# A change to a kernel

A Trainium2 kernel in raw Bass. Each change is traced through the code before it is run; then its result is given, and at the end why.

## The inputs

From the reference program:

~~~python
kernel_name = 'mk_conv_preact_d2_conv_nchw512_33f758'
_drawn_inputs = setup_inputs
def setup_inputs(seed: int = 0):
    np.random.seed(seed)
    _w = jnp.asarray
    def _rec_inputs():
        import jax
        import jax.numpy as jnp
        _gk = jax.random.key(seed)
        x = -0.000125 + 0.9999 * jax.random.normal(jax.random.fold_in(_gk, 1), (16, 512, 64, 64), jnp.float32)
        return x
    x = _rec_inputs()
    def _L0_conv_setup():
        import jax, jax.numpy as jnp
        import numpy as np
        KERNEL_SIZE = 5
        EPS = 1e-06
        def spatial_descriptor(x, k):
            b, c, h, w = x.shape
            p = k // 2
            xp = jnp.pad(x, ((0, 0), (0, 0), (p, p), (p, p)))
            corrs = [jnp.sum(x * jax.lax.dynamic_slice(xp, (0, 0, di, dj), (b, c, h, w)), axis=1) for di in range(k) for dj in range(k)]
            return jnp.stack(corrs, axis=1)
        key = jax.random.key(seed)
        k1, k2 = jax.random.split(key)
        b, c, h, w = (16, 512, 64, 64)
        hidden = 512
        input_dim = c + KERNEL_SIZE * KERNEL_SIZE
        x = jax.random.normal(k1, (b, c, h, w), dtype=jnp.float32)
        W = jax.random.normal(k2, (hidden, input_dim), dtype=jnp.float32) * (1.0 / np.sqrt(input_dim))
        bias = jnp.zeros((hidden,), dtype=jnp.float32)
        return {'x': x, 'W': W, 'bias': bias}
    _L0_conv_all = _L0_conv_setup()
    _L0_conv_in = {k: v for k, v in _L0_conv_all.items() if k in ('W', 'bias', )}
    del _L0_conv_all
    def _L1_conv_setup():
        import jax, jax.numpy as jnp
        import numpy as np
        KERNELS = (1, 3, 5, 7, 9, 11, 13)
        def _maxpool_same(x, k):
            if k == 1:
                return x
            return jax.lax.reduce_window(x, -jnp.inf, jax.lax.max, window_dimensions=(1, 1, k, k), window_strides=(1, 1, 1, 1), padding='SAME')
        key = jax.random.key(seed)
        k_x, k_w1, k_b1, k_w2, k_b2 = jax.random.split(key, 5)
        b, c, h, w = (8, 512, 64, 64)
        c16 = c // 16
        x = jax.random.normal(k_x, (b, c, h, w), dtype=jnp.float32)
        w1 = jax.random.normal(k_w1, (c16, c), dtype=jnp.float32) * (1.0 / np.sqrt(c))
        b1 = jax.random.normal(k_b1, (c16,), dtype=jnp.float32) * 0.1
        w2 = jax.random.normal(k_w2, (c, c16), dtype=jnp.float32) * (1.0 / np.sqrt(c16))
        b2 = jax.random.uniform(k_b2, (c,), dtype=jnp.float32, minval=0.0, maxval=6.0)
        return {'x': x, 'w1': w1, 'b1': b1, 'w2': w2, 'b2': b2}
    _L1_conv_all = _L1_conv_setup()
    _L1_conv_in = {k: v for k, v in _L1_conv_all.items() if k in ('w1', 'b1', 'w2', 'b2', )}
    del _L1_conv_all
    return {
        "x": x,
        "L0_conv_W": _L0_conv_in["W"],
        "L0_conv_bias": _L0_conv_in["bias"],
        "L1_conv_w1": _L1_conv_in["w1"],
        "L1_conv_b1": _L1_conv_in["b1"],
        "L1_conv_w2": _L1_conv_in["w2"],
        "L1_conv_b2": _L1_conv_in["b2"],
    }
def setup_inputs(seed=0):
    import zlib
    import numpy as np
    out = dict(_drawn_inputs(seed))
    spreads = {'L0_conv_bias': (0.0, 0.1)}
    factors = {'L1_conv_w1': 7.04, 'L1_conv_b1': 3.854}
    for name, (base, spread) in spreads.items():
        noise = np.random.default_rng([zlib.crc32(name.encode()), seed]).standard_normal(out[name].shape)
        drawn = base * np.exp(spread * noise) if base else spread * noise
        out[name] = jnp.asarray(drawn.astype(out[name].dtype))
    for name, factor in factors.items():
        out[name] = (out[name] * factor).astype(out[name].dtype)
    return out
~~~

## The kernel

This version passes the check below. Parts that the changes do not touch are left out, as marked.

~~~python
import numpy as np
from contextlib import ExitStack
import concourse.bass as bass
from concourse import mybir
P = 128
C, H, W = 512, 64, 64
PIX = H * W
CT = C // P
ROWS = 8
CH = H // ROWS
CW = ROWS * W
NB = H // 2
PAIRS = ROWS // 2
PRING = 2 * PAIRS
AFTER, SAME, BEFORE = range(3)
KS = 5
D = KS * KS
CG = 16
HID = 32
NCLS = 6
SC = 64.0
EPS = 1e-5
EPS_D = 1e-6
RING = 4
LOWEST = -3.4028234663852886e38
PADC = 6
REC = 4
# ... lines 28 to 59 stand in the diff
    ALU, ACT, AX = mybir.AluOpType, mybir.ActivationFunctionType, mybir.AxisListType
    B = x.shape[0]
    NC = B * CT
# ... lines 63 to 69 stand in the diff
    y_dram = nc.dram_tensor("y_planes", [NPL, PIX], fp32, kind="Internal").ap()
    y_v = y_dram.rearrange("(b t p) n -> b p t n", t=CT, p=P)
    no_out = nc.dram_tensor("no_out", [NT, REC], fp32, kind="Internal").ap()
    rec_dram = nc.dram_tensor("plane_records", [NPL, REC], fp32, kind="Internal").ap()
    ctx = ExitStack()
    with ctx:
        def sem(name):
            return ctx.enter_context(nc.semaphore(name))
        def sb(name, shape, dt):
# ... lines 79 to 87 stand in the diff
        ones = cst[:, o:o + P]; o += P
        bias_sb = sb("bias_sb", [P, CT], fp32)
        epsd = sb("epsd", [P, 1], fp32)
        epsg = sb("epsg", [P, 1], fp32)
# ... lines 92 to 95 left out
        ymv = sb("ymv", [P, B * CT * 2], fp32)
# ... lines 97 to 99 left out
        gbias = sb("gbias", [P, CT], fp32)
        grstd = sb("grstd", [P, CT], fp32)
        ARENA = 50944
        arena = sb("arena", [P, ARENA], fp32)
        pos = [0]
        def take(n):
            pos[0] += n
            assert pos[0] <= ARENA
            return arena[:, pos[0] - n:pos[0]]
        take(2 * CT * PIX)
        gh = take(CT * RING * CW // 2).bitcast(fp16).rearrange("p (t n) -> p t n", t=CT)
        gl = take(CT * RING * CW // 2).bitcast(fp16).rearrange("p (t n) -> p t n", t=CT)
# ... lines 112 to 126 stand in the diff
        v = lambda n: take(n)
        pos[0] = (B - 2) % 2 * CT * PIX
        w1_sb = v(CT * HID).rearrange("p (t e) -> p t e", t=CT)
        w2_sb = v(C)
        b1_sb = v(1)
        b2_sb = v(CT)
        pos[0] = 2 * CT * PIX
        sm, sd, sa, sr, scc, sgap = (v(NC) for _ in range(6))
        score, cls, fs, fb, tmp = (v(NC) for _ in range(5))
        hid = v(B)
        onehot = v(NCLS * NC)
        incl = v(NCLS * NC)
        rank = v(NCLS * NC)
        zeros = v(NC)
# ... lines 141 to 159 left out
        hbuf_f = v((H + 2 * PADC) * W)
        hbuf = hbuf_f.rearrange("p (h w) -> p h w", w=W)
        small_f = v(2 * H * (W + 2))
        small = small_f.rearrange("p (s h w) -> p s h w", s=2, h=H)
        big = v(2 * PIX).rearrange("p (s n) -> p s n", s=2)
        half_m, half_w = v(36 * W), v(36 * W)
# ... lines 166 to 168 left out
        diag = v(2 * 3 * P).rearrange("p (s k n) -> p s k n", s=2, k=3)
        cls_i = v(NT).bitcast(i32)
        idx = v(BUFS).bitcast(i32)
        const_t = v(2)
# ... lines 173 to 179 stand in the diff
        y_stored = [sem(f"y_stored{q}") for q in range(4)]
        s_xagg = sem("s_xagg")
        s_gavg = sem("s_gavg")
        s_gsq = sem("s_gsq")
# ... lines 184 to 193 left out
        s_sq = sem("s_sq")
        s_norm = sem("s_norm")
        s_root = sem("s_root")
        s_rinv = sem("s_rinv")
# ... lines 198 to 203 stand in the diff
        s_y = sem("s_y")
        s_ymv = sem("s_ymv")
        s_yagg = sem("s_yagg")
        s_newton = sem("s_newton")
        s_issue = sem("s_issue")
        s_carry = sem("s_carry")
        s_w12 = sem("s_w12")
# ... lines 211 to 226 left out
        s_rows = sem("s_rows")
        s_own = sem("s_own")
        s_pool = sem("s_pool")
        s_diag = sem("s_diag")
# ... lines 231 to 240 stand in the diff
                end = min(2 * t + 4, H, (row // (RING * ROWS) + 1) * RING * ROWS)
                parts.append(((row - 2 * t) * W, (row % (RING * ROWS)) * W, (end - row) * W))
                row = end
            return parts
        @block.sync
        def _(sp):
            sp.dma_start(cst[:, :], consts[:, :]).then_inc(s_const, 16)
            sp.dma_start(bias_sb[:, :], bias.rearrange("(t p) -> p t", p=P),
                         allow_slow_non_contiguous=True).then_inc(s_const, 16)
            for q in range(4):
                sp.dma_start(xs_quarter(0, q), x_v[0, :, :, q * 1024:(q + 1) * 1024]).then_inc(x_loaded[q], 16)
# ... lines 252 to 308 stand in the diff
            pool.wait_ge(s_conv, B * CH * CT)
            pool.iota(plane_i.rearrange("p (n a) -> p n a", a=1), [[C, B], [P, CT]], base=0, channel_multiplier=1)\
                .then_inc(s_iota, 1)
            pool.iota(tnum_i, [[1, NT]], base=0, channel_multiplier=0).then_inc(s_iota, 1)
            pool.iota(lane_i, [[1, P]], base=0, channel_multiplier=0).then_inc(s_iota, 1)
            pool.wait_ge(s_sorted, 1)
            for q in range(4):
                pool.wait_ge(y_stored[q], 16 * B)
            pool.wait_ge(s_rec, 16)
            def class_of(t):
                return pool.value_load(cls_i[0:1, bass.ds(t, 1)], min_val=0, max_val=NCLS)
            def gather(t, b):
                pool.sem_inc(s_issue, 1)
                pool.memset(recs_in[:, b, :], 0.0)
                pool.tensor_copy(idx[:, b:b + 1], ids_i[:, bass.ds(t, 1)]).then_inc(s_idx, 1)
# ... lines 324 to 335 left out
            def scatter(t, b):
# ... lines 337 to 343 left out
                with pool.Else():
                    pool.dma_start(no_out[bass.ds(t, 1), :], bufs[0:1, b, 0:REC]).then_inc(written[b], 16)
            def step(t, u):
                if not (isinstance(t, int) and t < 2):
                    pool.wait_ge(written[(u + 2) % BUFS], ((t - 2) // BUFS + 1) * 16 if isinstance(t, int)
# ... lines 349 to 357 left out
            with pool.Fori(1, NT // BUFS - 1) as g:
# ... lines 359 to 366 left out
                pool.wait_ge(written[b], NT // BUFS * 16)
        @block.scalar
        def _(act):
# ... lines 370 to 376 stand in the diff
                    act.wait_ge(s_chunk_used, i * CH + c - RING + 1)
                for ct in range(CT):
# ... lines 379 to 389 stand in the diff
                if isinstance(n, int) and n < 2:
# ... lines 391 to 397 stand in the diff
                half = (c % 2) * PAIRS * P
                n = (PAIRS - 1) * P if c == CH - 1 else PAIRS * P
                act.activation(bq[:, AFTER, half:half + n], psum[:, BANK_N, 0:n], ACT.Copy).then_inc(s_after, 1)
            def image(i, last):
                for c in range(CH):
# ... lines 403 to 426 stand in the diff
            group_root(0)
            for c in range(3):
                normalise(0, c, first=True)
            after(0, 0)
            image(0, False)
            if B > 2:
                with act.Fori(1, B - 1) as i:
                    image(i, False)
            image(B - 1, True)
            for o in range(CT):
                conv_out(B * CH - 1, o)
            act.wait_ge(s_smm, 2)
            act.activation(sr, psum[:, 1, 0:NC], ACT.Sqrt, bias=epsg[:, :]).then_inc(s_sroot, 1)
# ... lines 440 to 457 left out
            def results(t, u):
                act.wait_ge(s_diag, t + 1)
                with act.If(class_of(t) < NCLS):
                    for b in range(8):
                        act.wait_ge(s_mix, t * 8 + b + 1)
                        act.activation(bufs[:, u, b * CW:(b + 1) * CW], psum[:, b, :], ACT.Identity,
                                       bias=const_t[:, u % 2:u % 2 + 1]).then_inc(s_res, 1)
# ... lines 465 to 495 left out
        def _(dve):
            def split_conv_weights():
                dve.wait_ge(s_const, 48)
                dve.tensor_scalar(stage_w, stage_w, SC, None, ALU.mult).then_inc(s_wsplit, 1)
                dve.wait_ge(s_wsplit, 1)
                dve.tensor_copy(wh, stage_w).then_inc(s_wsplit, 1)
                dve.wait_ge(s_wsplit, 2)
                dve.tensor_tensor(wl, stage_w, wh, ALU.subtract).then_inc(s_wsplit, 1)
            def split_descriptor_weights():
                dve.wait_ge(s_wd_in, 48)
                dve.tensor_scalar(stage_d, stage_d, SC, None, ALU.mult).then_inc(s_wsplit, 1)
                dve.wait_ge(s_wsplit, 4)
                dve.tensor_copy(wd, stage_d).then_inc(s_wsplit, 1)
                dve.wait_ge(s_wsplit, 5)
                dve.tensor_tensor(wd[32:64, :], stage_d[32:64, :], wd[32:64, :], ALU.subtract).then_inc(s_wsplit, 1)
            def x_stats(i, q, ct):
                if ct == 0:
                    dve.wait_ge(x_loaded[q], (i + 1) * 16)
                for c in (2 * q, 2 * q + 1):
                    last = dve.bn_stats(bnx[:, ct, c, :], xs(ct, c * CW, CW, i % 2))
                if q == 3 and ct == CT - 1:
                    last.then_inc(s_vchain, 1)
            def group_sums(i):
# ... lines 519 to 521 left out
                for ct in range(CT):
                    last = dve.bn_aggr(aggx[:, ct, :], bnx[:, ct, :, :].rearrange("p c s -> p (c s)"))
                last.then_inc(s_xagg, 1)
            def group_spreads(i):
                b = i * STATS_CHAIN
                dve.wait_ge(s_xagg, 2 * i + 1)
                dve.wait_ge(s_gavg, 2 * i + 1)
                dve.tensor_copy(gm[:, :], psum[:, BANK_N, 0:CT]).then_inc(s_vchain, 1)
                dve.wait_ge(s_vchain, b + 2)
                dve.tensor_tensor(gd[:, :], aggx[:, :, 0], gm[:, :], ALU.subtract).then_inc(s_vchain, 1)
                dve.wait_ge(s_vchain, b + 3)
                dve.tensor_tensor(gd[:, :], gd[:, :], gd[:, :], ALU.mult).then_inc(s_vchain, 1)
                dve.wait_ge(s_vchain, b + 4)
                dve.tensor_tensor(gd[:, :], gd[:, :], aggx[:, :, 1], ALU.add).then_inc(s_xagg, 1)
            def group_values(i):
                b = i * STATS_CHAIN
                dve.wait_ge(s_gsq, i + 1)
                dve.reciprocal(gd[:, :], grs[:, :]).then_inc(s_vchain, 1)
                dve.wait_ge(s_vchain, b + 5)
                dve.tensor_tensor(grs[:, :], gd[:, :], gd[:, :], ALU.mult).then_inc(s_vchain, 1)
                dve.wait_ge(s_vchain, b + 6)
                dve.scalar_tensor_tensor(grs[:, :], psum[:, BANK_N, CT:2 * CT], EPS, grs[:, :],
                                         ALU.add, ALU.mult).then_inc(s_vchain, 1)
                dve.wait_ge(s_vchain, b + 7)
                dve.tensor_scalar(grs[:, :], grs[:, :], -0.5 * SC, 1.5 * SC, ALU.mult, ALU.add).then_inc(s_newton, 1)
                dve.wait_ge(s_newton, 3 * i + 1)
                dve.tensor_tensor(grstd[:, :], grs[:, :], gd[:, :], ALU.mult).then_inc(s_newton, 1)
# ... lines 549 to 551 left out
            def low_parts(i, c, stats=None):
                n0 = (i * CH + c) * CT
                slot = slice((c % RING) * CW, (c % RING + 1) * CW)
                for ct in range(CT):
                    dve.wait_ge(s_gh, n0 + ct + 1)
                    dve.tensor_tensor(gl[:, ct, slot], g32[:, ct % 2, :], gh[:, ct, slot],
                                      ALU.subtract).then_inc(s_gl, 1)
                    if stats:
                        stats(ct)
            def mask(i, t):
# ... lines 562 to 564 left out
                if t + 1 < NB and before_:
                    base = bq_off + SAME * PRING * P + same
                    dst = arena[:, base:base + 2 * (PRING + 1) * P]\
                        .rearrange("p (r n) -> p r n", r=2)[:, :, 0:P]
                    dve.tensor_tensor(dst, psum[:, bank, 0:2 * P].rearrange("p (r n) -> p r n", r=2),
                                      band.unsqueeze(1).to_broadcast([P, 2, P]), ALU.mult).then_inc(s_masked, 1)
                    return
                if t + 1 < NB:
                    dve.tensor_tensor(bq[:, BEFORE, before_:before_ + P], psum[:, bank, P:2 * P], band, ALU.mult)
                dve.tensor_tensor(bq[:, SAME, same:same + P], psum[:, bank, 0:P], band, ALU.mult).then_inc(s_masked, 1)
            def residual(i, c, o):
                n = (i * CH + c) * CT + o
                y = xs(o, c * CW, CW, i % 2)
                dve.wait_ge(s_relu, n + 1)
                dve.tensor_tensor(y, y, relu[:, o % 2, :], ALU.add).then_inc(s_added, 1)
                dve.wait_ge(s_added, n + 1)
                dve.bn_stats(bny[:, o, c, :], y).then_inc(s_y, 1)
# ... lines 582 to 599 stand in the diff
                        res = [lambda o=o: residual(i, c - 1, o) for o in range(CT)]
                    elif first:
# ... lines 602 to 617 stand in the diff
                        low_parts(i, c + 3, (lambda ct: x_stats(i + 1, c, ct)) if c < 4 and not last else None)
                    elif not last:
                        low_parts(i + 1, c + 3 - CH)
# ... lines 621 to 626 stand in the diff
                dve.sem_inc(s_carry, 1)
                for ct in range(CT):
                    ins = dve.bn_aggr(aggy[:, ct, :], bny[:, ct, :, :].rearrange("p c s -> p (c s)"))
                ins.then_inc(s_yagg, 1)
                dve.wait_ge(s_yagg, i + 1)
                dve.tensor_copy(ymv[:, bass.ds(i * (2 * CT), 2 * CT)],
                                aggy[:, :, :].rearrange("p t s -> p (t s)")).then_inc(s_ymv, 1)
            def sort_planes():
# ... lines 635 to 640 left out
                dve.wait_ge(s_ymv, B)
                dve.wait_ge(s_conv, B * CH * CT)
# ... lines 643 to 655 left out
                dve.tensor_tensor(sgap, sd, sa, ALU.mult).then_inc(s_sstat, 1)
                dve.wait_ge(s_w12, 64)
# ... lines 658 to 683 left out
                dve.tensor_tensor(recs[:, :, 3], tmp, scc, ALU.mult).then_inc(s_recs, 1)
# ... lines 685 to 733 left out
                dve.wait_ge(s_placed, NC // COLS)
# ... lines 735 to 738 left out
            def pools(t, s, k):
                used = [0]
                def op(dst, a, b, wait=True, signal=s_own):
# ... lines 742 to 747 left out
                def window(src, mid, dst, r, signal=s_own):
# ... lines 749 to 765 left out
                    op(dst(1), mid(core, 0, 32), src(1 + r, 32), wait=False, signal=signal)
# ... lines 767 to 770 left out
                def rows(i, n):
# ... lines 772 to 810 left out
            dve.memset(epsd[:, :], EPS_D * SC * SC)
            dve.memset(epsg[:, :], EPS)
            for q in range(4):
                for ct in range(CT):
                    x_stats(0, q, ct)
# ... lines 816 to 818 left out
                    split_descriptor_weights()
            group_sums(0)
            group_spreads(0)
# ... lines 822 to 828 stand in the diff
                    image(i, False, False)
            image(B - 1, False, True)
            for o in range(CT):
                residual(B - 1, CH - 1, o)
            keep_stats(B - 1)
            sort_planes()
            for q in range(4):
                dve.wait_ge(y_stored[q], 16 * B)
            for side in (slice(0, PADC), slice(PADC + W, WP)):
# ... lines 838 to 841 left out
            for s in range(2):
                dve.memset(small[:, s, :, 0:W + 2:W + 1], LOWEST).then_inc(s_pads, 1)
# ... lines 844 to 850 left out
        def _(pe):
            def product(dst, w, m, k, nk):
                return pe.matmul(dst, w, m, start=(k == 0), stop=(k == nk - 1))
            def gram(i, t):
# ... lines 855 to 857 left out
                for col, ring, n in gram_parts(t):
                    for ct in range(CT):
                        sh, sl = gh[:, ct, own:own + 2 * W], gl[:, ct, own:own + 2 * W]
                        mh, ml = gh[:, ct, ring:ring + n], gl[:, ct, ring:ring + n]
                        dst = psum[:, GRAM0 + t % 2, col:col + n]
                        product(dst, sh, mh, 3 * ct, 3 * CT)
                        product(dst, sh, ml, 3 * ct + 1, 3 * CT)
                        last = product(dst, sl, mh, 3 * ct + 2, 3 * CT)
                last.then_inc(s_gram, 1)
            def conv(i, c, o):
                if not (isinstance(i, int) and i == 0 and c == 0):
                    pe.wait_ge(s_relu, (i * CH + c - 1) * CT + o + 1)
                slot = slice((c % RING) * CW, (c % RING + 1) * CW)
                for ct in range(CT):
                    h, l = wh[:, ct, o * P:(o + 1) * P], wl[:, ct, o * P:(o + 1) * P]
                    dst = psum[:, o, :]
                    pe.matmul(dst, h, gh[:, ct, slot], start=(ct == 0), stop=False)
                    pe.matmul(dst, h, gl[:, ct, slot], start=False, stop=False)
                    last = pe.matmul(dst, l, gh[:, ct, slot], start=False, stop=(ct == CT - 1))
                if o == CT - 1:
                    last.then_inc(s_chunk_used, 1)
            def picks(i, c):
# ... lines 880 to 894 stand in the diff
                if isinstance(i, int) and i == 0 and c == 0:
                    pe.wait_ge(s_vchain, STATS_CHAIN)
                else:
                    pe.wait_ge(s_root, i * CH + c)
                for t in range(PAIRS * c, min(PAIRS * (c + 1), NB - 1)):
                    last = pe.transpose(psum[:, BANK_N, (t % PAIRS) * P:(t % PAIRS + 1) * P],
                                        bq[:, BEFORE, ((t + 1) % PRING) * P:((t + 1) % PRING + 1) * P], ident)
                last.then_inc(s_turned, 1)
            def norm(i, c, last):
# ... lines 904 to 919 stand in the diff
                if not (isinstance(i, int) and i == 0):
                    pe.wait_ge(s_after, (i - 1) * CH + STATS_AT + 2)
                pe.matmul(psum[:, BANK_N, 0:CT], gavg, aggx[:, :, 0], start=True, stop=True).then_inc(s_gavg, 1)
            def group_spread(i):
                pe.wait_ge(s_xagg, 2 * i + 2)
                pe.matmul(psum[:, BANK_N, CT:2 * CT], gavg, gd[:, :], start=True, stop=True).then_inc(s_gavg, 1)
            def image(i, last):
                for c in range(CH):
# ... lines 928 to 942 stand in the diff
                        conv(i, c, convs.pop(0))
                        turn_blocks(*nxt)
                    for n, o in enumerate(convs):
                        conv(i, c, o)
                        if c == STATS_AT and not last and n == 0:
                            group_average(i + 1)
                    if c == STATS_AT and not last:
                        group_spread(i + 1)
            pe.wait_ge(s_wsplit, 6)
            group_average(0)
            group_spread(0)
            for t in range(PAIRS):
                pe.wait_ge(s_gl, (2 if t == PAIRS - 1 else 1) * CT)
                gram(0, t)
            turn_blocks(0, 0)
            image(0, False)
            if B > 2:
# ... lines 960 to 966 stand in the diff
            pe.matmul(psum[:, 0, 0:NC], gavg, sm, start=True, stop=True).then_inc(s_smm, 1)
            pe.wait_ge(s_sstat, 2)
            pe.matmul(psum[:, 1, 0:NC], gavg, tmp, start=True, stop=True).then_inc(s_smm, 1)
            pe.wait_ge(s_sstat, 3)
            pe.wait_ge(s_w12, 64)
            gap = sgap.rearrange("p (b t) -> p b t", t=CT)
            for ct in range(CT):
                last = product(psum[0:HID, 2, 0:B], w1_sb[:, ct, :], gap[:, :, ct], ct, CT)
            last.then_inc(s_smm, 1)
            pe.wait_ge(s_sstat, 4)
            for ct in range(CT):
                last = pe.matmul(psum[:, 3, ct * B:(ct + 1) * B], w2_sb[0:HID, ct * P:(ct + 1) * P], hid[0:HID, :],
                                 start=True, stop=True)
            last.then_inc(s_smm, 1)
            pe.wait_ge(s_sstat, 5)
            pe.matmul(psum[:, 4, 0:NCLS * NC], before, onehot, start=True, stop=True).then_inc(s_smm, 1)
            pe.matmul(psum[:, 5, 0:NCLS * NC], ones, onehot, start=True, stop=True).then_inc(s_smm, 1)
            def place(g, u):
                pe.wait_ge(s_at, g + 1)
                for j in range(COLS):
                    last = pe.matmul(psum[:, 6, 0:NT], at_lane[:, u, j, :], at_tile[:, u, j, :],
                                     start=isinstance(g, int) and g == 0 and j == 0, stop=True, skip_group_check=True)
                last.then_inc(s_placed, 1)
# ... lines 990 to 1009 left out
            def mix_banks(t, u, s, with_small):
                for b in range(8):
                    if not (isinstance(t, int) and t == 0):
                        pe.wait_ge(s_res, (t - 1) * 8 + b + 1)
                    dst = psum[:, b, :]
                    pe.matmul(dst, diag[:, s, 0, :], bufs[:, u, b * CW:(b + 1) * CW], start=True, stop=False)
                    if with_small:
                        pe.matmul(dst, diag[:, s, 1, :], small[:, s, b * ROWS:(b + 1) * ROWS, 1:W + 1],
                                  start=False, stop=False)
                    pe.matmul(dst, diag[:, s, 2, :], big[:, s, b * CW:(b + 1) * CW], start=False, stop=True)\
# ... lines 1020 to 1023 left out
            with pe.Fori(1, NT // BUFS) as g:
                for u in range(BUFS):
                    mix(g * BUFS + u, u)
def kernel(x, L0_conv_W, L0_conv_bias, L1_conv_w1, L1_conv_b1, L1_conv_w2, L1_conv_b2):
    import concourse.bacc as _bacc
# ... lines 1029 to 1035 stand in the diff
    arrays, args = {}, []
    for name, a in ins.items():
        a = np.ascontiguousarray(a)
        arrays[f"in_{name}"] = a
        args.append(nc.dram_tensor(f"in_{name}", a.shape, mybir.dt.from_np(a.dtype), kind="ExternalInput").ap())
    out = nc.dram_tensor("out", x.shape, mybir.dt.float32, kind="ExternalOutput").ap()
# ... lines 1042 to 1044 left out
~~~

## The check

Each version is built for the chip and then run in the instruction-level simulator with its race detector on. The run must end, and the outputs must be finite and agree with the reference within bounds. A version can fail by a data race, a semaphore race, a deadlock, NaN or inf, wrong values, a read of memory that it has not written, or a refusal by the build. The simulator fills memory that was never written with NaN and refuses most reads of bytes that still belong to an earlier tile.

## Change 1, to the kernel above

~~~diff
--- before.py
+++ after.py
@@ -28,32 +28,35 @@
 MAGIC = 1.5 * 2.0 ** 23
 BUFS = 4
 REP = 3 * 32
+QUADS = 4
+QW = CW // QUADS
 def const_arrays():
     p = np.arange(P)
-    r, w = p // W, p % W
-    q = np.arange(2 * W)
-    band = (np.abs(w[:, None] - (q % W)[None, :]) <= KS // 2).astype(np.float32)
-    pick = np.zeros((P, 3, 2, REP), np.float32)
+    k, r, j = p // 16, p // 8 % 2, p % 8
+    w = 8 * j + k
+    band = (np.abs(w[:, None] - w[None, :]) <= KS // 2).astype(np.float32)
+    pick = np.zeros((P, 3, 2, QUADS, 32), np.float32)
     for role in range(3):
         for e in range(2):
-            di = r + 2 * (1 - role) - e
-            ok = np.abs(di) <= KS // 2
-            for rep in range(3):
-                pick[p[ok], role, e, (32 * rep + (di + 2) * KS + w % KS)[ok]] = 1.0
-    ssum = np.zeros((P, REP), np.float32)
-    ssum[:D] = 2.0 ** -12
+            for t in range(QUADS):
+                di = r + 2 * (1 - role) - e
+                rho = (k - 2 * t + 2) % 8
+                ok = (np.abs(di) <= KS // 2) & (rho < 6)
+                pick[p[ok], role, e, t, (rho * KS + di + 2)[ok]] = 1.0
+    ssum = (p[:, None] // 32 == p[None, :] // 32).astype(np.float32) * 2.0 ** -12
     gavg = (p[:, None] // CG == p[None, :] // CG).astype(np.float32) / CG
     ident = np.eye(P, dtype=np.float32)
     before = (p[:, None] < p[None, :]).astype(np.float32)
     ones = np.ones((P, P), np.float32)
     return np.concatenate([band, pick.reshape(P, -1), ssum, gavg, ident, before, ones], axis=1)
-CONST_W = 2 * W + 3 * 2 * REP + REP + 4 * P
+CONST_W = P + 3 * 2 * QUADS * 32 + P + 4 * P
 def turned_rows():
-    rows = np.zeros((D, KS), np.int64)
-    for k in range(KS):
-        for di in range(KS):
-            for dj in range(-2, 3):
-                rows[di * KS + (k + dj) % KS, k] = C + di * KS + dj + 2
+    rows = np.full((32, 2), C, np.int64)
+    for par in range(2):
+        for rho in range(6):
+            for di in range(KS):
+                if 0 <= rho - par < KS:
+                    rows[rho * KS + di, par] = C + di * KS + rho - par
     return rows
 def build(nc, x, wt, wturn, bias, w1t, b1, w2t, b2, consts, out):
     fp32, fp16, i32 = mybir.dt.float32, mybir.dt.float16, mybir.dt.int32
@@ -63,7 +66,7 @@
     NPL = NC * P
     NT = -(-(NC + NCLS - 1) // BUFS) * BUFS
     COLS = min(8, NC // 2)
-    assert B >= 2 and NC % (2 * COLS) == 0
+    assert B >= 4 and NC % (2 * COLS) == 0
     nc.disable_value_cache = True
     x_v = x.rearrange("b (t p) h w -> b p t (h w)", p=P)
     out_rows = out.rearrange("b c h w -> (b c) (h w)")
@@ -79,9 +82,10 @@
             return ctx.enter_context(nc.sbuf_tensor(name, shape, dt))
         cst = sb("cst", [P, CONST_W], fp32)
         o = 0
-        band = cst[:, o:o + 2 * W]; o += 2 * W
-        pick = cst[:, o:o + 6 * REP].rearrange("p (r e m) -> p r e m", r=3, e=2); o += 6 * REP
-        ssum = cst[:, o:o + REP]; o += REP
+        band = cst[:, o:o + P]; o += P
+        pick = cst[:, o:o + 6 * QUADS * 32].rearrange("p (r e t m) -> p r e t m", r=3, e=2, t=QUADS)
+        o += 6 * QUADS * 32
+        ssum = cst[:, o:o + P]; o += P
         gavg = cst[:, o:o + P]; o += P
         ident = cst[:, o:o + P]; o += P
         before = cst[:, o:o + P]; o += P
@@ -112,15 +116,17 @@
         g32 = take(2 * CW).rearrange("p (s n) -> p s n", s=2)
         bq_off = pos[0]
         bq = take(3 * PRING * P).rearrange("p (r n) -> p r n", r=3)
-        sq = take(CW)
-        fn = take(CW)
+        sq = take(QW)
+        fn = take(QW)
+        fh = take(QW).bitcast(fp16).rearrange("p (s n) -> p s n", s=2)
+        fl = take(QW).bitcast(fp16).rearrange("p (s n) -> p s n", s=2)
         tpair = take(CW).bitcast(fp16).rearrange("p (s n) -> p s n", s=2)
         relu = take(2 * CW).rearrange("p (s n) -> p s n", s=2)
         wh = take(CT * C // 2).bitcast(fp16).rearrange("p (t n) -> p t n", t=CT)
         wl = take(CT * C // 2).bitcast(fp16).rearrange("p (t n) -> p t n", t=CT)
-        wd = take(KS * C // 2).bitcast(fp16)
+        wd = take(2 * C // 2).bitcast(fp16)
         stage_w = arena[:, CT * PIX:CT * PIX + CT * C].rearrange("p (t n) -> p t n", t=CT)
-        stage_d = arena[:, CT * PIX + CT * C:CT * PIX + (CT + KS) * C]
+        stage_d = arena[:, CT * PIX + CT * C:CT * PIX + (CT + 2) * C]
         def xs_quarter(par, q):
             return arena[:, bass.ds(par * (CT * PIX), CT * PIX)]\
                 .rearrange("p (t n) -> p t n", t=CT)[:, :, q * (PIX // 4):(q + 1) * (PIX // 4)]
@@ -173,7 +179,6 @@
         psum = ctx.enter_context(nc.psum_tensor("psum", [P, 8, 512], fp32))
         GRAM0, BANK_A, BANK_N = 4, 6, 7
         s_const = sem("s_const")
-        s_stage = sem("s_stage")
         s_wd_in = sem("s_wd_in")
         s_wsplit = sem("s_wsplit")
         x_loaded = [sem(f"x_loaded{q}") for q in range(4)]
@@ -198,6 +203,7 @@
         s_fn = sem("s_fn")
         s_th = sem("s_th")
         s_t = sem("s_t")
+        grouped = [sem(f"grouped{h}") for h in range(2)]
         s_conv = sem("s_conv")
         s_relu = sem("s_relu")
         s_added = sem("s_added")
@@ -231,10 +237,15 @@
         s_mix = sem("s_mix")
         s_res = sem("s_res")
         block = ctx.enter_context(nc.Block())
+        GROUPED = 3 * QUADS * 16
         STATS_CHAIN = 7
         STATS_AT = 4
         def xs(ct, lo, n, par):
             return arena[:, bass.ds(par * (CT * PIX) + (ct * PIX + lo), n)]
+        def turned(a):
+            return a.rearrange("p (u r j k) -> p u k r j", r=2, j=8, k=8)
+        def classed(a):
+            return a.rearrange("p (u k r j) -> p u k r j", k=8, r=2, j=8)
         def gram_parts(t):
             parts, row = [], 2 * t
             while row < min(2 * t + 4, H):
@@ -252,57 +263,75 @@
                 if q == 0:
                     sp.dma_start(stage_w, wt[0:C, :].rearrange("(t p) n -> p t n", p=P)).then_inc(s_const, 16)
                 if q == 1:
-                    sp.wait_ge(s_stage, 1)
                     for rep in range(3):
-                        sp.dma_start(stage_d[32 * rep:32 * rep + D, :], wturn[:, :]).then_inc(s_wd_in, 16)
+                        sp.dma_start(stage_d[32 * rep:32 * rep + 32, :], wturn[:, :]).then_inc(s_wd_in, 16)
             sp.wait_ge(s_wsplit, 6)
             sp.wait_ge(s_vchain, 1)
             for q in range(4):
                 sp.dma_start(xs_quarter(1, q), x_v[1, :, :, q * 1024:(q + 1) * 1024]).then_inc(x_loaded[q], 16)
-            def quarters(i, load_next):
-                for q in range(4):
-                    sp.wait_ge(s_y, i * (CH * CT) + (q + 1) * 2 * CT)
-                    sp.dma_start(y_v[bass.ds(i, 1), :, :, q * 1024:(q + 1) * 1024].rearrange("b p t n -> p (b t) n"),
-                                 xs_quarter(i % 2, q)).then_inc(y_stored[q], 16)
-                    if load_next and q > 0:
-                        load(i, q - 1)
-                if load_next:
-                    load(i, 3)
+            def regroup(i, c):
+                n, half = i * CH + c, c % 2
+                sp.wait_ge(s_th, n + 1)
+                if not (isinstance(i, int) and i == 0 and c < 2):
+                    sp.wait_ge(s_conv, (n - 1) * CT)
+                for rep, src in ((0, fh), (1, fh), (2, fl)):
+                    if rep == 2:
+                        sp.wait_ge(s_t, n + 1)
+                    for t in range(QUADS):
+                        sp.dma_start(tpair[32 * rep:32 * rep + 32, half, t * QW:(t + 1) * QW],
+                                     src[32 * t:32 * t + 32, half, :]).then_inc(grouped[half], 16)
+            def store(i, q):
+                sp.wait_ge(s_y, i * (CH * CT) + (q + 1) * 2 * CT)
+                sp.dma_start(y_v[bass.ds(i, 1), :, :, q * 1024:(q + 1) * 1024].rearrange("b p t n -> p (b t) n"),
+                             xs_quarter(i % 2, q)).then_inc(y_stored[q], 16)
             def load(i, q):
                 sp.wait_ge(y_stored[q], (i + 1) * 16)
                 sp.dma_start(xs_quarter(i % 2, q),
                              x_v[bass.ds(i + 2, 1), :, :, q * 1024:(q + 1) * 1024].rearrange("b p t n -> p (b t) n"))\
                   .then_inc(x_loaded[q], 16)
-            if B > 2:
-                with sp.Fori(0, B - 2) as i:
-                    quarters(i, True)
-            quarters(B - 2, False)
-            for q in range(4):
-                sp.wait_ge(y_stored[q], 16 * (B - 1))
-            sp.dma_start(w1_sb, w1t.rearrange("(t p) e -> p t e", p=P)).then_inc(s_w12, 16)
-            sp.dma_start(w2_sb[0:HID, :], w2t[:, :]).then_inc(s_w12, 16)
-            sp.dma_start(b1_sb[0:HID, :], b1.rearrange("(e a) -> e a", a=1)).then_inc(s_w12, 16)
-            sp.dma_start(b2_sb, b2.rearrange("(t p) -> p t", p=P), allow_slow_non_contiguous=True).then_inc(s_w12, 16)
-            quarters(B - 1, False)
+            def image(i, prev=True, load_prev=True, load_own=True):
+                for c in range(CH):
+                    regroup(i, c)
+                    if c == 0 and prev:
+                        store(i - 1, 3)
+                    if c % 2 == 0 and c:
+                        store(i, c // 2 - 1)
+                    if c < 2 and load_prev:
+                        load(i - 1, 2 + c)
+                    if c in (4, 6) and load_own:
+                        load(i, c // 2 - 2)
+                    if c == 2 and not (load_prev or load_own):
+                        second_layer_weights()
+            def second_layer_weights():
+                for q in range(4):
+                    sp.wait_ge(y_stored[q], 16 * (B - 1))
+                sp.dma_start(w1_sb, w1t.rearrange("(t p) e -> p t e", p=P)).then_inc(s_w12, 16)
+                sp.dma_start(w2_sb[0:HID, :], w2t[:, :]).then_inc(s_w12, 16)
+                sp.dma_start(b1_sb[0:HID, :], b1.rearrange("(e a) -> e a", a=1)).then_inc(s_w12, 16)
+                sp.dma_start(b2_sb, b2.rearrange("(t p) -> p t", p=P), allow_slow_non_contiguous=True).then_inc(s_w12, 16)
+            image(0, prev=False, load_prev=False)
+            with sp.Fori(1, B - 2) as i:
+                image(i)
+            image(B - 2, load_own=False)
+            image(B - 1, load_prev=False, load_own=False)
+            store(B - 1, 3)
             sp.wait_ge(s_recs, 1)
             sp.dma_start(rec_dram.rearrange("(n p) e -> p n e", p=P), recs).then_inc(s_rec, 16)
             for q in range(4):
                 sp.wait_ge(y_stored[q], 16 * B)
         @block.gpsimd
         def _(pool):
-            pool.memset(stage_d, 0.0).then_inc(s_stage, 1)
             def image(i):
                 for c in range(CH):
                     n = i * CH + c
-                    th = tpair[0:REP, c % 2, :]
+                    half = c % 2
                     pool.wait_ge(s_fn, n + 1)
                     if not (isinstance(i, int) and i == 0 and c < 2):
-                        pool.wait_ge(s_conv, (i * CH + c - 1) * CT)
+                        pool.wait_ge(grouped[half], (i * (CH // 2) + c // 2) * GROUPED)
                     pool.sem_inc(s_issue, 1)
-                    pool.tensor_copy(th, fn[0:REP, :]).then_inc(s_th, 1)
+                    pool.tensor_copy(fh[:, half, :], fn).then_inc(s_th, 1)
                     pool.wait_ge(s_th, n + 1)
-                    tl = tpair[64:96, c % 2, :]
-                    pool.tensor_tensor(tl, fn[64:96, :], tl, ALU.subtract).then_inc(s_t, 1)
+                    pool.tensor_tensor(fl[:, half, :], fn, fh[:, half, :], ALU.subtract).then_inc(s_t, 1)
             image(0)
             with pool.Fori(1, B) as i:
                 image(i)
@@ -370,7 +399,7 @@
             def group_root(k):
                 act.wait_ge(s_gavg, 2 * k + 2)
                 act.activation(grs[:, :], psum[:, BANK_N, CT:2 * CT], ACT.Sqrt, bias=epsg[:, :]).then_inc(s_gsq, 1)
-            def normalise(i, c, first=False):
+            def normalise(i, c, first=False, between=None):
                 n0 = (i * CH + c) * CT
                 act.wait_ge(s_newton, 3 * i + 3)
                 if not first:
@@ -379,11 +408,13 @@
                     if not (isinstance(n0, int) and n0 + ct < 2):
                         act.wait_ge(s_gl, n0 + ct - 1)
                     act.sem_inc(s_carry_a, 1)
-                    piece = xs(ct, c * CW, CW, i % 2)
-                    act.activation(g32[:, ct % 2, :], piece, ACT.Identity, bias=gbias[:, ct:ct + 1],
+                    piece = turned(xs(ct, c * CW, CW, i % 2))
+                    act.activation(classed(g32[:, ct % 2, :]), piece, ACT.Identity, bias=gbias[:, ct:ct + 1],
                                    scale=grstd[:, ct:ct + 1])
-                    act.activation(gh[:, ct, (c % RING) * CW:(c % RING + 1) * CW], piece, ACT.Identity,
+                    act.activation(classed(gh[:, ct, (c % RING) * CW:(c % RING + 1) * CW]), piece, ACT.Identity,
                                    bias=gbias[:, ct:ct + 1], scale=grstd[:, ct:ct + 1]).then_inc(s_gh, 1)
+                    if between and ct == 1:
+                        between()
             def conv_out(chunk, o):
                 n = chunk * CT + o
                 act.wait_ge(s_conv, n + 1)
@@ -391,7 +422,7 @@
                     pass
                 else:
                     act.wait_ge(s_added, n - 1)
-                act.activation(relu[:, o % 2, :], psum[:, o, :], ACT.Relu, bias=bias_sb[:, o:o + 1],
+                act.activation(turned(relu[:, o % 2, :]), classed(psum[:, o, :]), ACT.Relu, bias=bias_sb[:, o:o + 1],
                                scale=1.0 / (SC * SC)).then_inc(s_relu, 1)
             def after(i, c):
                 act.wait_ge(s_turned, i * CH + c + 1)
@@ -403,24 +434,24 @@
                     n = i * CH + c
                     first = isinstance(n, int) and n == 0
                     act.wait_ge(s_pick, n + 1)
-                    act.activation(sq[0:D, :], psum[0:D, BANK_A, :], ACT.Square).then_inc(s_sq, 1)
+                    act.activation(sq, psum[:, BANK_A, 0:QW], ACT.Square).then_inc(s_sq, 1)
+                    act.wait_ge(s_norm, n + 1)
+                    act.activation(sq, psum[:, BANK_N, 0:QW], ACT.Sqrt, bias=epsd[:, :]).then_inc(s_root, 1)
                     if not first:
-                        conv_out(n - 1, 0)
-                        conv_out(n - 1, 1)
-                    act.wait_ge(s_norm, n + 1)
-                    act.activation(sq[0:REP, :], psum[0:REP, BANK_N, :], ACT.Sqrt,
-                                   bias=epsd[0:REP, :]).then_inc(s_root, 1)
-                    if not first:
-                        conv_out(n - 1, 2)
-                        conv_out(n - 1, 3)
+                        for o in range(CT):
+                            conv_out(n - 1, o)
                     if c + 1 < CH:
-                        after(i, c + 1)
+                        turn = lambda: after(i, c + 1)
                     elif not last:
-                        after(i + 1, 0)
+                        turn = lambda: after(i + 1, 0)
+                    else:
+                        turn = lambda: None
                     if c + 3 < CH:
-                        normalise(i, c + 3, first=first)
+                        normalise(i, c + 3, first=first, between=turn)
                     elif not last:
-                        normalise(i + 1, c + 3 - CH)
+                        normalise(i + 1, c + 3 - CH, between=turn)
+                    else:
+                        turn()
                     if c == STATS_AT and not last:
                         group_root(i + 1)
             act.wait_ge(s_wsplit, 1)
@@ -582,18 +613,18 @@
             def descriptor(i, c):
                 n = i * CH + c
                 dve.wait_ge(s_root, n + 1)
-                dve.reciprocal(sq[0:REP, :], sq[0:REP, :]).then_inc(s_rinv, 1)
+                dve.reciprocal(sq, sq).then_inc(s_rinv, 1)
                 dve.wait_ge(s_rinv, n + 1)
                 if not (isinstance(n, int) and n == 0):
                     dve.wait_ge(s_t, n)
-                dve.tensor_tensor(fn[0:REP, :], psum[0:REP, BANK_A, :], sq[0:REP, :], ALU.mult).then_inc(s_fn, 1)
+                dve.tensor_tensor(fn, psum[:, BANK_A, 0:QW], sq, ALU.mult).then_inc(s_fn, 1)
             def masks_of(i, c, between):
                 if not (isinstance(i, int) and i == 0 and c == 0):
                     dve.wait_ge(s_pick, i * CH + c)
                 for k in range(PAIRS):
                     mask(i, PAIRS * c + k)
-                    if between:
-                        between[k]()
+                    for f in between[k]:
+                        f()
             def image(i, first, last):
                 for c in range(CH):
                     if c > 0:
@@ -602,16 +633,15 @@
                         res = []
                     else:
                         res = [lambda o=o: residual(i - 1, CH - 1, o) for o in range(CT)]
+                    between = [[lambda: descriptor(i, c)], res[0:1], res[1:2], res[2:4]]
                     if c + 1 < CH:
-                        masks_of(i, c + 1, res)
+                        masks_of(i, c + 1, between)
                     elif not last:
-                        masks_of(i + 1, 0, res)
+                        masks_of(i + 1, 0, between)
                     else:
-                        for f in res:
-                            f()
-                    descriptor(i, c)
-                    if c == STATS_AT and not last:
-                        group_spreads(i + 1)
+                        for fs_ in between:
+                            for f in fs_:
+                                f()
                     if c == 0 and not first:
                         keep_stats(i - 1)
                     if c + 3 < CH:
@@ -621,6 +651,7 @@
                     if c == STATS_AT - 1 and not last:
                         group_sums(i + 1)
                     if c == STATS_AT and not last:
+                        group_spreads(i + 1)
                         group_values(i + 1)
             def keep_stats(i):
                 dve.wait_ge(s_y, (i + 1) * CH * CT)
@@ -822,7 +853,7 @@
             group_values(0)
             for c in range(3):
                 low_parts(0, c)
-            masks_of(0, 0, [])
+            masks_of(0, 0, [[]] * PAIRS)
             image(0, True, False)
             if B > 2:
                 with dve.Fori(1, B - 1) as i:
@@ -880,15 +911,18 @@
                 pe.wait_ge(s_after, i * CH + c + 1)
                 if not (isinstance(i, int) and i == 0 and c == 0):
                     pe.wait_ge(s_fn, i * CH + c)
-                dst = psum[0:REP, BANK_A, :].rearrange("p (u e w) -> p u e w", e=2, w=W)
-                src = bq[:, :, (c % 2) * PAIRS * P:(c % 2 + 1) * PAIRS * P]\
-                    .rearrange("p r (u e w) -> p r u e w", e=2, w=W)
+                half = (c % 2) * PAIRS * P
                 for e in range(2):
                     for k, role in enumerate((BEFORE, AFTER, SAME)):
                         u0 = 1 if role == BEFORE and c == 0 else 0
                         u1 = PAIRS - 1 if role == AFTER and c == CH - 1 else PAIRS
-                        last = pe.matmul(dst[:, u0:u1, e, :], pick[:, role, e, :], src[:, role, u0:u1, e, :],
-                                         start=(e == 0 and k == 0), stop=True, skip_group_check=True)
+                        src = bq[:, role, half:half + PAIRS * P]\
+                            .rearrange("p (u t q r j) -> p t r q u j", t=QUADS, q=2, r=2, j=8)
+                        for t in range(QUADS):
+                            dst = psum[32 * t:32 * t + 32, BANK_A, 0:QW]\
+                                .rearrange("p (q u r j) -> p r q u j", q=2, r=2, j=8)
+                            last = pe.matmul(dst[:, e, :, u0:u1, :], pick[:, role, e, t, :], src[:, t, e, :, u0:u1, :],
+                                             start=(e == 0 and k == 0), stop=True, skip_group_check=True)
                 last.then_inc(s_pick, 1)
             def turn_blocks(i, c):
                 pe.wait_ge(s_masked, i * NB + PAIRS * (c + 1))
@@ -904,16 +938,16 @@
                 pe.wait_ge(s_sq, i * CH + c + 1)
                 if c == STATS_AT + 1 and not last:
                     pe.wait_ge(s_vchain, (i + 2) * STATS_CHAIN)
-                pe.matmul(psum[0:REP, BANK_N, :], ssum[0:D, :], sq[0:D, :], start=True, stop=True)\
-                  .then_inc(s_norm, 1)
-            def tail(n, half):
-                pe.wait_ge(s_t, n + 1)
-                src = tpair[0:REP, half, :].rearrange("p (r w) -> p r w", w=W)
+                pe.matmul(psum[:, BANK_N, 0:QW], ssum, sq, start=True, stop=True).then_inc(s_norm, 1)
+            def tail(i, c):
+                half = c % 2
+                pe.wait_ge(grouped[half], (i * (CH // 2) + c // 2 + 1) * GROUPED)
+                src = tpair[0:REP, half, :].rearrange("p (t q u s) -> p q u t s", t=QUADS, q=2, u=PAIRS)
                 for o in range(CT):
-                    dst = psum[:, o, :].rearrange("p (r w) -> p r w", w=W)
-                    for k in range(KS):
-                        last = pe.matmul(dst[:, :, k::KS], wd[0:REP, k * C + o * P:k * C + (o + 1) * P],
-                                         src[:, :, k::KS], start=False, stop=True, skip_group_check=True)
+                    dst = psum[:, o, :].rearrange("p (u t q s) -> p q u t s", u=PAIRS, t=QUADS, q=2)
+                    for par in range(2):
+                        last = pe.matmul(dst[:, par], wd[0:REP, par * C + o * P:par * C + (o + 1) * P],
+                                         src[:, par], start=False, stop=True, skip_group_check=True)
                     last.then_inc(s_conv, 1)
             def group_average(i):
                 pe.wait_ge(s_xagg, 2 * i + 1)
@@ -928,15 +962,16 @@
                     nxt = (i, c + 1) if c + 1 < CH else None if last else (i + 1, 0)
                     convs = list(range(CT))
                     picks(i, c)
-                    if not (isinstance(i, int) and i == 0 and c == 0):
-                        tail(i * CH + c - 1, (c - 1) % 2)
                     if nxt:
                         pe.wait_ge(s_gl, (i * CH + min(c + 3, CH)) * CT if c + 1 < CH else ((i + 1) * CH + 2) * CT)
                         gram(nxt[0], PAIRS * nxt[1])
+                    norm(i, c, last)
+                    if nxt:
                         gram(nxt[0], PAIRS * nxt[1] + 1)
-                    else:
-                        conv(i, c, convs.pop(0))
-                    norm(i, c, last)
+                    if c:
+                        tail(i, c - 1)
+                    elif not (isinstance(i, int) and i == 0):
+                        tail(i - 1, CH - 1)
                     if nxt:
                         gram(nxt[0], PAIRS * nxt[1] + 2)
                         gram(nxt[0], PAIRS * nxt[1] + 3)
@@ -960,7 +995,7 @@
                 with pe.Fori(1, B - 1) as i:
                     image(i, False)
             image(B - 1, True)
-            tail(B * CH - 1, (CH - 1) % 2)
+            tail(B - 1, CH - 1)
             stats = ymv[:, :].rearrange("p (n s) -> p n s", s=2)
             pe.wait_ge(s_relu, B * CH * CT)
             pe.wait_ge(s_sstat, 1)
@@ -1029,7 +1064,7 @@
     from concourse.bass_utils import run_bass_kernel_spmd as _run
     nc = _bacc.Bacc("TRN2", target_bir_lowering=False, num_devices=1)
     ins = {
-        "x": x, "wt": L0_conv_W[:, :C].T, "wturn": L0_conv_W.T[turned_rows()].reshape(D, KS * C),
+        "x": x, "wt": L0_conv_W[:, :C].T, "wturn": L0_conv_W.T[turned_rows()].reshape(32, 2 * C),
         "bias": L0_conv_bias, "w1t": L1_conv_w1.T, "b1": L1_conv_b1,
         "w2t": L1_conv_w2.T, "b2": L1_conv_b2, "consts": const_arrays(),
     }
~~~

### Trace

1. Hunks in order.
- Constants: pixel order in a row pair becomes p = 16k+8r+j with w = 8j+k; new `band`, `pick` [P,3,2,4,32], `ssum` [P,P], `turned_rows` (32,2).
- `B >= 4`; `cst` slices resized.
- `sq`, `fn` become 128 wide; `fh`, `fl` are new; `wd` and `stage_d` shrink to 2C columns.
- `s_stage` goes, `grouped[2]` and `GROUPED` come, with `turned`/`classed`.
- SP: the wait on `s_stage` goes, three copies of `wturn` go to `stage_d`, and `regroup`, `store`, `image`, `second_layer_weights` are new.
- Pool: the memset of `stage_d` goes; it now writes `fh`, `fl`.
- ACT: permuted views, `sq` over 128 partitions, `after` moved inside `normalise`.
- DVE: `descriptor` moves after the first mask; `group_spreads` moves after `low_parts`.
- PE: `picks` in four column tiles, `norm` [P,P], `tail` with two parities, new order.
- Host: `wturn` is (32, 2C).

2. Does the permutation agree across stages? `turned` reads (u r j k) as u k r j and `classed` writes (u k r j). Column 16k+8r+j therefore holds pixel (r, 8j+k), as `const_arrays` has it. `band` compares w with w in that order. The r and j steps of `turned` are 64 and 8, within four free dims. This agrees.

3. Are the picks right? For centre class 2t+q and neighbour offset dj, rho = (k-2t+2)%8 = q+dj+2, which lies in 0..5. The row is 5·rho+di+2, at most 29; rows 30 and 31 get zero weights, so zero is written there. The output is 32 partitions from 32t, one of the starts 0/32/64/96 that the Trainium skill's tensor-engine page gives for column tiles. `start` is set on e=0, k=0 for each t. The skill's PSUM page says that such a matmul clears the whole bank on the quadrants written, so each t clears its own. At c=0, BEFORE skips u=0; AFTER then finds clear bits and overwrites. At c=7, AFTER stops at u=3 and the others cover u=3. All 128×128 elements are written before `Square`.

4. Does `tail` use matching weights? `tpair` columns run t·128+q·64+u·16+s; `dst` runs u·128+t·32+q·16+s. Both are seen as q u t s. Partitions 0-31 hold fh against high weights, 32-63 fh against low ones, 64-95 fl against high ones, as `split_descriptor_weights` makes them. Filler rows point at weight row C, finite, and meet a descriptor value of zero because `band` zeroed it. Values hold.

5. Who writes `stage_d` now? The view is `arena[:, CT*PIX + CT*C:CT*PIX + (CT + 2) * C]`, all 128 partitions by 1024 columns. The removed line was `pool.memset(stage_d, 0.0)`, which covered all 128. What remains is `stage_d[32 * rep:32 * rep + 32, :]` for rep 0, 1, 2, that is partitions 0-31, 32-63 and 64-95. Partitions 96-127 have no printed writer.
The readers without a partition slice are unchanged: `dve.tensor_scalar(stage_d, stage_d, SC, None, ALU.mult)` and `dve.tensor_copy(wd, stage_d)`.
Could another write land there first? Columns CT·PIX+2048 to +3072 lie in the parity 1 image buffer. That is loaded only after `sp.wait_ge(s_wsplit, 6)`, so after these reads. `stage_w` ends at CT·PIX+2048, where `stage_d` starts. Image 0 fills parity 0, below CT·PIX. `take(2 * CT * PIX)` keeps the other working buffers above. The unprinted lines around the DVE start cannot be seen, but the printed SP, Pool and ACT starts hold no such write.
So the first `tensor_scalar` on `stage_d` reads 32 partitions that were never written, NaN in the simulator. The matmuls take only `wd[0:REP]`, so the output would not be touched, yet the read itself is on the list of failures.

6. `regroup`: twelve DMAs of 16 make 192 = `GROUPED` = 3·4·16. For chunk n it waits `s_th` n+1, then `s_conv` (n-1)·4, so the tail of n-2 is done with that half. `fl` waits for `s_t`. Pool rewrites `fh` half only after `grouped[half]` reaches the total of earlier chunks: for c=2 of image 0, 1·192; for c=0 of image 1, 4·192. Only one chunk at a time is in flight per `grouped` semaphore. `fn` is rewritten after `s_t` n. This is ordered.

7. `second_layer_weights` runs in image B-1 at c=2. In the same trip `store(i, c // 2 - 1)` = store(B-1, 0) is issued before it. Then `sp.wait_ge(y_stored[q], 16 * (B - 1))` for q=0, with B=16, waits for 240. Stores 0..14 give 240, but store 15 is already issued and can add up to 16. Was store(14, 0) waited for earlier? Image B-2 has `load_own=False`, so no `load(14, 0)` waits on `y_stored[0]`, and image B-1 has `load_prev=False`. If nothing else shows store 14 complete by then, the wait can be met by increments of store 15 mixed with a partial store 14. The skill's DMA page warns of exactly this for two DMAs sharing one semaphore. For q=1..3 the last store issued is of image B-2, so those waits are exact. This is a possible second fault, a semaphore race, and it would come only in the last image.

8. Can the new order deadlock? PE in chunk c: picks, gram 0, norm, gram 1, tail c-1, gram 2, gram 3, conv, turn. DVE: mask 0, descriptor (needs norm and root), mask 1, residual 0 (needs tail c-1), mask 2, residual 1, mask 3, residuals 2 and 3. ACT: square, root, four `conv_out`; number 2 needs residual 0, which needs mask 1 and gram 1, before the tail. `after` follows `turn_blocks`, which needs mask 3 and conv 0 with relu 0. No cycle appears.
At c=4 the average waits for `after` of chunk 5; `group_spreads` follows `low_parts`; `group_root` follows `normalise`; `norm` of 5 waits for the chain.
SP: load(i-1, 3) comes at c=1 of image i, and x_stats(i+1, 3) needs it at c=3.

9. Weighing: the unwritten partitions 96-127 of `stage_d` are read during weight set-up on every schedule, before any descriptor work. A race on `y_stored[0]` would come much later. The forecast is a failure by the read of never-written memory; it could be reported as NaN on the way.

Verdict before the run: it reads memory that it has not written, or goes out of bounds (chance of passing: 8 in 100).

### Result

The version read memory that it had not written, or went out of bounds.

~~~text
RuntimeError: Attempt to read data for sbuf tensor arena (id: 20) accessed memory that's partially uninitialized
~~~

## Trying a fix

Step 5 found it: the arena read is the full-partition stage_d scale, with 96-127 unwritten after the memset went. Both DVE operations need only 0:REP, as the matmuls do. For step 7's possible `y_stored[0]` race, the wait also moves before store(B-1, 0).

~~~diff
--- before.py
+++ after.py
@@ -301,5 +301,5 @@
                     if c in (4, 6) and load_own:
                         load(i, c // 2 - 2)
-                    if c == 2 and not (load_prev or load_own):
+                    if c == 1 and not (load_prev or load_own):
                         second_layer_weights()
             def second_layer_weights():
@@ -535,7 +535,7 @@
             def split_descriptor_weights():
                 dve.wait_ge(s_wd_in, 48)
-                dve.tensor_scalar(stage_d, stage_d, SC, None, ALU.mult).then_inc(s_wsplit, 1)
+                dve.tensor_scalar(stage_d[0:REP, :], stage_d[0:REP, :], SC, None, ALU.mult).then_inc(s_wsplit, 1)
                 dve.wait_ge(s_wsplit, 4)
-                dve.tensor_copy(wd, stage_d).then_inc(s_wsplit, 1)
+                dve.tensor_copy(wd[0:REP, :], stage_d[0:REP, :]).then_inc(s_wsplit, 1)
                 dve.wait_ge(s_wsplit, 5)
                 dve.tensor_tensor(wd[32:64, :], stage_d[32:64, :], wd[32:64, :], ALU.subtract).then_inc(s_wsplit, 1)
~~~

The three DMAs write exactly the 96 partitions now read, and tail reads no others of wd. At c=1 of image B-1 all stores of image B-2 are issued and none of B-1, so each wait for 16*(B-1) is exact. That wait needs no later regroup, so no cycle is added. A later fault hidden behind the early stop, in the permuted views or the new order, remains the main risk. Chance of passing: 80 in 100.

The patched version passed the check.

The pass confirms the three edits together; it was not run on a chip. Limiting both operations to `[0:REP, :]` cures the unwritten read and gives up nothing of the change. Moving `second_layer_weights()` to `c == 1` was not tested alone, so the pass does not prove that the check needed it. With it, SP waits for `store(B - 2, 3)` before `regroup(B - 1, 2)`. By the code, calling it at `c == 2` ahead of the store would also do; that was not run.

## Why change 1 failed

The check's text lists a read of memory not written as a failure; for a DVE operation such as this one the read is refused whether or not a later result uses the bytes. Before the change, `pool.memset(stage_d, 0.0)` covered all 128 partitions, and `sp.wait_ge(s_stage, 1)` kept the loads behind it. The printed matmuls take only `wd[0:REP, ...]`, so on a chip the stale rows would reach no output. That rests on the code, not on a chip run.

The trace in hindsight. The forecast was right, and step 5 decided it. A statement of step 4 needs correcting. Step 4 gives `band` as the reason for every filler row's zero, but rows 30 and 31 are zero because `pick` sets nothing for them, as step 3 says; the result is the same.

Step 7 leaves the race open. No wait on `y_stored[0]` comes between `store(14, 0)` and the wait for 240, but `regroup(15, 2)` before it waits for `s_conv`, which follows the DMAs of `regroup(15, 0)`, issued after `store(14, 0)` on the same queue. The original kernel kept this wait ahead of every store of the last image, and the patched version does so again. The run of change 1 stopped at the unwritten read, and the patched version changes both places.

The pass also bears out, for the simulator, steps 2 to 4, 6 and 8: pixel order, picks, tail weights, regroup and no deadlock. Step 5 rested partly on the unprinted DVE start, and said so.

To carry over. When a change drops a memset of a staging buffer and reshapes the loads into it, compare the partitions the loads write with those each later operation reads, even where the final matmul uses fewer.
